# Pacing of the indirect row scatters in the GpSimd program of the first-layer routing stage (`route2`)

A Trainium2 kernel in raw Bass, reviewed for correctness before it was run.

## The reference

~~~python
import numpy as np
import jax
import jax.numpy as jnp
def _softmax(x, axis=-1):
    return jax.nn.softmax(x, axis=axis)
def _gelu(x):
    return jax.nn.gelu(x, approximate=True)
def _silu(x):
    return jax.nn.silu(x)
def _sigmoid(x):
    return jax.nn.sigmoid(x)
def _layernorm(x, axis=-1, eps=1e-05):
    m = jnp.mean(x, axis=axis, keepdims=True)
    v = jnp.var(x, axis=axis, keepdims=True)
    return (x - m) / jnp.sqrt(v + eps)
def _scatter_add(tgt, idx, src, axis=0):
    return tgt.at[idx].add(src)
def _segment_sum(src, seg, n):
    return jax.ops.segment_sum(src, seg, n)
kernel_name = 'mk_seq_preln_d2_jaxref_r8_b7c2e4'
def setup_inputs(seed: int=0):
    np.random.seed(seed)
    _w = jnp.asarray
    def _L0_attn_setup():
        import jax, jax.numpy as jnp
        import numpy as np
        B, T = (4, 256)
        D_MODEL = 128
        N_HEADS = 8
        HEAD_DIM = 32
        KV_LRANK = 64
        def _orthogonalize_per_head(w):
            chunks = w.reshape(N_HEADS, HEAD_DIM, D_MODEL)
            def ns(m):
                A = m @ m.T
                Bm = 1.5 * jnp.eye(HEAD_DIM, dtype=m.dtype) - 0.5 * A
                return Bm @ m
            return jax.vmap(ns)(chunks).reshape(w.shape)
        key = jax.random.key(seed)
        ks = jax.random.split(key, 6)
        def lin(k, out_dim, in_dim):
            bound = 1.0 / np.sqrt(in_dim)
            return jax.random.uniform(k, (out_dim, in_dim), jnp.float32, -bound, bound)
        Wq = _orthogonalize_per_head(lin(ks[0], N_HEADS * HEAD_DIM, D_MODEL))
        return {'x': jax.random.normal(ks[1], (B, T, D_MODEL), jnp.float32), 'Wq': Wq, 'Wkv_down': lin(ks[2], KV_LRANK, D_MODEL), 'Wk_up': lin(ks[3], N_HEADS * HEAD_DIM, KV_LRANK), 'Wv_up': lin(ks[4], N_HEADS * HEAD_DIM, KV_LRANK), 'Wo': lin(ks[5], D_MODEL, N_HEADS * HEAD_DIM)}
    _L0_attn_in = _L0_attn_setup()
    def _L0_ffn_setup():
        import jax, jax.numpy as jnp
        import numpy as np
        B, S, D, E, F = (2, 128, 128, 14, 256)
        key = jax.random.key(seed)
        k0, k1, k2, k3 = jax.random.split(key, 4)
        h = jax.random.normal(k0, (B, S, D), jnp.float32)
        gate_w = jax.random.normal(k1, (E, D), jnp.float32) * 0.02
        w1 = jax.random.normal(k2, (E, D, F), jnp.float32) * (1.0 / np.sqrt(D).astype(np.float32))
        b1 = jnp.zeros((E, F), jnp.float32)
        w2 = jax.random.normal(k3, (E, F, D), jnp.float32) * (1.0 / np.sqrt(F).astype(np.float32))
        b2 = jnp.zeros((E, D), jnp.float32)
        return {'h': h, 'gate_w': gate_w, 'w1': w1, 'b1': b1, 'w2': w2, 'b2': b2}
    _L0_ffn_in = _L0_ffn_setup()
    def _L1_attn_setup():
        import jax, jax.numpy as jnp
        import numpy as np
        D_MODEL = 128
        N_HEADS = 16
        HEAD_DIM = D_MODEL // N_HEADS
        EPS = 1e-06
        def _feature_map(t):
            return jax.nn.relu(t) + EPS
        key = jax.random.key(seed)
        ks = jax.random.split(key, 5)
        b, s = (2, 256)
        x = jax.random.normal(ks[0], (b, s, D_MODEL), dtype=jnp.float32)
        scale = 1.0 / np.sqrt(D_MODEL)
        Wq = jax.random.normal(ks[1], (D_MODEL, D_MODEL), dtype=jnp.float32) * scale
        Wk = jax.random.normal(ks[2], (D_MODEL, D_MODEL), dtype=jnp.float32) * scale
        Wv = jax.random.normal(ks[3], (D_MODEL, D_MODEL), dtype=jnp.float32) * scale
        Wo = jax.random.normal(ks[4], (D_MODEL, D_MODEL), dtype=jnp.float32) * scale
        return {'x': x, 'Wq': Wq, 'Wk': Wk, 'Wv': Wv, 'Wo': Wo}
    _L1_attn_in = _L1_attn_setup()
    def _L1_ffn_setup():
        import math
        import jax, jax.numpy as jnp
        import numpy as np
        D_MODEL = 128
        D_FF = 512
        N_EXPERTS = 8
        CAPACITY_FACTOR = 1.25
        L, B = (64, 8)
        def _route(tokens, router_w):
            T = tokens.shape[0]
            E = router_w.shape[0]
            capacity = int(math.ceil(T / E * CAPACITY_FACTOR))
            logits = tokens @ router_w.T
            probs = jax.nn.softmax(logits, axis=-1)
            top1_idx = jnp.argmax(probs, axis=-1)
            top1_prob = jnp.max(probs, axis=-1)
            order = jnp.lexsort((-top1_prob, top1_idx))
            sorted_e = top1_idx[order]
            counts = jnp.bincount(top1_idx, length=E)
            start = jnp.cumsum(counts) - counts
            pos_in_group = jnp.arange(T) - start[sorted_e]
            keep_sorted = pos_in_group < capacity
            keep = jnp.zeros((T,), bool).at[order].set(keep_sorted)
            return jnp.where(keep, top1_idx, 0).astype(jnp.int32)
        key = jax.random.key(seed)
        ks = jax.random.split(key, 6)
        s_in = 1.0 / math.sqrt(D_MODEL)
        s_ff = 1.0 / math.sqrt(D_FF)
        return {'x': jax.random.normal(ks[0], (L, B, D_MODEL), dtype=jnp.float32), 'router_w': jax.random.uniform(ks[1], (N_EXPERTS, D_MODEL), minval=-s_in, maxval=s_in), 'W1': jax.random.uniform(ks[2], (N_EXPERTS, D_MODEL, D_FF), minval=-s_in, maxval=s_in), 'b1': jax.random.uniform(ks[3], (N_EXPERTS, D_FF), minval=-s_in, maxval=s_in), 'W2': jax.random.uniform(ks[4], (N_EXPERTS, D_FF, D_MODEL), minval=-s_ff, maxval=s_ff), 'b2': jax.random.uniform(ks[5], (N_EXPERTS, D_MODEL), minval=-s_ff, maxval=s_ff)}
    _L1_ffn_in = _L1_ffn_setup()
    _d = {'L0_attn_x': _L0_attn_in['x'], 'L0_attn_Wq': _L0_attn_in['Wq'], 'L0_attn_Wkv_down': _L0_attn_in['Wkv_down'], 'L0_attn_Wk_up': _L0_attn_in['Wk_up'], 'L0_attn_Wv_up': _L0_attn_in['Wv_up'], 'L0_attn_Wo': _L0_attn_in['Wo'], 'L0_ffn_gate_w': _L0_ffn_in['gate_w'], 'L0_ffn_w1': _L0_ffn_in['w1'], 'L0_ffn_b1': _L0_ffn_in['b1'], 'L0_ffn_w2': _L0_ffn_in['w2'], 'L0_ffn_b2': _L0_ffn_in['b2'], 'L1_attn_Wq': _L1_attn_in['Wq'], 'L1_attn_Wk': _L1_attn_in['Wk'], 'L1_attn_Wv': _L1_attn_in['Wv'], 'L1_attn_Wo': _L1_attn_in['Wo'], 'L1_ffn_router_w': _L1_ffn_in['router_w'], 'L1_ffn_W1': _L1_ffn_in['W1'], 'L1_ffn_b1': _L1_ffn_in['b1'], 'L1_ffn_W2': _L1_ffn_in['W2'], 'L1_ffn_b2': _L1_ffn_in['b2']}
    _x0 = _d['L0_attn_x']
    _d['L0_attn_x'] = jax.random.normal(jax.random.fold_in(jax.random.key(seed), 1), (8, 1024, 128), dtype=_x0.dtype)
    del _x0
    return _d
def reference(L0_attn_x, L0_attn_Wq, L0_attn_Wkv_down, L0_attn_Wk_up, L0_attn_Wv_up, L0_attn_Wo, L0_ffn_gate_w, L0_ffn_w1, L0_ffn_b1, L0_ffn_w2, L0_ffn_b2, L1_attn_Wq, L1_attn_Wk, L1_attn_Wv, L1_attn_Wo, L1_ffn_router_w, L1_ffn_W1, L1_ffn_b1, L1_ffn_W2, L1_ffn_b2):
    def _L0_attn_ref(x, Wq, Wkv_down, Wk_up, Wv_up, Wo):
        import jax, jax.numpy as jnp
        import numpy as np
        B, T = (4, 256)
        D_MODEL = 128
        N_HEADS = 8
        HEAD_DIM = 32
        KV_LRANK = 64
        def _orthogonalize_per_head(w):
            chunks = w.reshape(N_HEADS, HEAD_DIM, D_MODEL)
            def ns(m):
                A = m @ m.T
                Bm = 1.5 * jnp.eye(HEAD_DIM, dtype=m.dtype) - 0.5 * A
                return Bm @ m
            return jax.vmap(ns)(chunks).reshape(w.shape)
        b, t, _ = x.shape
        q = (x @ Wq.T).reshape(b, t, N_HEADS, HEAD_DIM)
        kv_latent = x @ Wkv_down.T
        k = (kv_latent @ Wk_up.T).reshape(b, t, N_HEADS, HEAD_DIM)
        v = (kv_latent @ Wv_up.T).reshape(b, t, N_HEADS, HEAD_DIM)
        scale = HEAD_DIM ** (-0.5)
        scores = jnp.einsum('bqhd,bkhd->bhqk', q, k) * scale
        attn = jax.nn.softmax(scores, axis=-1)
        out = jnp.einsum('bhqk,bkhd->bqhd', attn, v)
        out = out.reshape(b, t, N_HEADS * HEAD_DIM)
        return out @ Wo.T
    def _L0_ffn_ref(h, gate_w, w1, b1, w2, b2):
        import jax, jax.numpy as jnp
        import numpy as np
        B, S, D, E, F = (2, 128, 128, 14, 256)
        Bb, Ss, Dd = h.shape
        x = h.reshape(Bb * Ss, Dd)
        logits = x @ gate_w.T
        probs = jax.nn.softmax(logits, axis=-1)
        top2_p, top2_i = jax.lax.top_k(probs, 2)
        w = top2_p / jnp.maximum(top2_p.sum(-1, keepdims=True), 1e-10)
        hh = jnp.einsum('nd,edf->nef', x, w1) + b1
        hh = jax.nn.gelu(hh, approximate=False)
        all_out = jnp.einsum('nef,efd->ned', hh, w2) + b2
        n = jnp.arange(x.shape[0])
        out0 = all_out[n, top2_i[:, 0]]
        out1 = all_out[n, top2_i[:, 1]]
        moe_out = w[:, 0:1] * out0 + w[:, 1:2] * out1
        result = jnp.clip(x + moe_out, -100.0, 100.0).reshape(Bb, Ss, Dd)
        return result
    def _L1_attn_ref(x, Wq, Wk, Wv, Wo):
        import jax, jax.numpy as jnp
        import numpy as np
        D_MODEL = 128
        N_HEADS = 16
        HEAD_DIM = D_MODEL // N_HEADS
        EPS = 1e-06
        def _feature_map(t):
            return jax.nn.relu(t) + EPS
        b, s, _ = x.shape
        q = (x @ Wq.T).reshape(b, s, N_HEADS, HEAD_DIM)
        k = (x @ Wk.T).reshape(b, s, N_HEADS, HEAD_DIM)
        v = (x @ Wv.T).reshape(b, s, N_HEADS, HEAD_DIM)
        q = _feature_map(q).transpose(0, 2, 1, 3)
        k = _feature_map(k).transpose(0, 2, 1, 3)
        v = v.transpose(0, 2, 1, 3)
        kv = jnp.einsum('bhsd,bhsm->bhsdm', k, v)
        kv_cum = jnp.cumsum(kv, axis=2)
        out = jnp.einsum('bhsd,bhsdm->bhsm', q, kv_cum)
        k_cum = jnp.cumsum(k, axis=2)
        z = 1.0 / (jnp.einsum('bhsd,bhsd->bhs', q, k_cum) + EPS)
        out = out * z[..., None]
        out = out.transpose(0, 2, 1, 3).reshape(b, s, D_MODEL)
        return out @ Wo.T
    def _L1_ffn_ref(x, router_w, W1, b1, W2, b2):
        import math
        import jax, jax.numpy as jnp
        import numpy as np
        D_MODEL = 128
        D_FF = 512
        N_EXPERTS = 8
        CAPACITY_FACTOR = 1.25
        L, B = (64, 8)
        def _route(tokens, router_w):
            T = tokens.shape[0]
            E = router_w.shape[0]
            capacity = int(math.ceil(T / E * CAPACITY_FACTOR))
            logits = tokens @ router_w.T
            probs = jax.nn.softmax(logits, axis=-1)
            top1_idx = jnp.argmax(probs, axis=-1)
            top1_prob = jnp.max(probs, axis=-1)
            order = jnp.lexsort((-top1_prob, top1_idx))
            sorted_e = top1_idx[order]
            counts = jnp.bincount(top1_idx, length=E)
            start = jnp.cumsum(counts) - counts
            pos_in_group = jnp.arange(T) - start[sorted_e]
            keep_sorted = pos_in_group < capacity
            keep = jnp.zeros((T,), bool).at[order].set(keep_sorted)
            return jnp.where(keep, top1_idx, 0).astype(jnp.int32)
        Lx, Bx, D = x.shape
        T = Lx * Bx
        E = router_w.shape[0]
        tokens = x.reshape(T, D)
        final_e = _route(tokens, router_w)
        out = jnp.zeros_like(tokens)
        for e in range(E):
            h = jax.nn.relu(tokens @ W1[e] + b1[e])
            y = h @ W2[e] + b2[e]
            out = out + jnp.where((final_e == e)[:, None], y, 0.0)
        return out.reshape(Lx, Bx, D)
    x = L0_attn_x
    x = x + _L0_attn_ref(_layernorm(x, axis=-1), L0_attn_Wq, L0_attn_Wkv_down, L0_attn_Wk_up, L0_attn_Wv_up, L0_attn_Wo)
    x = x + _L0_ffn_ref(_layernorm(x, axis=-1), L0_ffn_gate_w, L0_ffn_w1, L0_ffn_b1, L0_ffn_w2, L0_ffn_b2)
    x = x + _L1_attn_ref(_layernorm(x, axis=-1), L1_attn_Wq, L1_attn_Wk, L1_attn_Wv, L1_attn_Wo)
    x = x + _L1_ffn_ref(_layernorm(x, axis=-1), L1_ffn_router_w, L1_ffn_W1, L1_ffn_b1, L1_ffn_W2, L1_ffn_b2)
    return x
_drawn_inputs = setup_inputs
def setup_inputs(seed=0):
    import zlib
    import numpy as np
    out = dict(_drawn_inputs(seed))
    spreads = {'L0_ffn_b1': (0.0, 0.1), 'L0_ffn_b2': (0.0, 0.1)}
    factors = {'L1_ffn_b1': 5.535, 'L1_ffn_b2': 4.466}
    for name, (base, spread) in spreads.items():
        noise = np.random.default_rng([zlib.crc32(name.encode()), seed]).standard_normal(out[name].shape)
        drawn = base * np.exp(spread * noise) if base else spread * noise
        out[name] = jnp.asarray(drawn.astype(out[name].dtype))
    for name, factor in factors.items():
        out[name] = (out[name] * factor).astype(out[name].dtype)
    return out
~~~

## The kernel before

This version passed the check below.

Parts that the change does not touch are left out, as marked.

~~~python
from contextlib import ExitStack
import concourse.bass as bass
from concourse import mybir
F32 = mybir.dt.float32
BF16 = mybir.dt.bfloat16
F16 = mybir.dt.float16
I32 = mybir.dt.int32
U32 = mybir.dt.uint32
ALU = mybir.AluOpType
ACT = mybir.ActivationFunctionType
AX = mybir.AxisListType
P = 128
B, T, D = 8, 1024, 128
NTOK = B * T
TILES = NTOK // P
G = 4
GT = G * P
GROUPS = TILES // G
H0, DH0, LR = 8, 32, 64
HW0 = H0 * DH0
UNITS = B * H0
KT = T // P
HALF = 512
SCALE = float(DH0) ** -0.5
F16_BOUND = 2.0 ** 12
MAX_UNIT = 2.0 ** 14
# ... lines 27 to 30 left out
BT = 256
REGION = NTOK + BT
LN_EPS = 1e-5
FEAT_EPS = 1e-6
# ... lines 35 to 46 left out
def semaphores(ctx, nc, prefix, odd):
# ... lines 48 to 50 left out
    def sem(name):
        held.append(nc.alloc_semaphore(f"{prefix}_{name}", num=next(ids)))
# ... lines 53 to 76 left out
def project(nc, c, X, x_in, w, q2, k2, v0, ESCALE):
    with ExitStack() as ctx:
        def sb(name, shape, dt=F32):
            return ctx.enter_context(nc.sbuf_tensor(name, shape, dt))
# ... lines 81 to 92 left out
        p_xT = ctx.enter_context(nc.psum_tensor("pj_pxT", [P, GT], F32))
        p_lat = ctx.enter_context(nc.psum_tensor("pj_plat", [P, GT], F32))
        p_qk = ctx.enter_context(nc.psum_tensor("pj_pqk", [P, 4, GT], F32))
        p_v = ctx.enter_context(nc.psum_tensor("pj_pv", [P, G, HW0], F32))
# ... lines 97 to 311 left out
SLOTS = 4
TURN = 5
SCORES = 2 * KT
RING = SCORES + 1
SCORE_BANKS = tuple(i % 3 for i in range(SLOTS * SCORES - 4)) + (0, 1, 0, 2)
MAX_BANKS = tuple(i % 3 for i in range(SLOTS * RING))
def last_use(banks, i):
    return next(d for d in range(1, len(banks)) if banks[i - d] == banks[i])
POOL_SUMS = (1, 2, 3, 4)
HALF_SUM = 5
SUMS = len(POOL_SUMS) + 1
def attend(nc, c, q2, k2, v0, o0, inv0, W0, w, ESCALE, wo, wg, oT):
    with ExitStack() as ctx:
        def sb(name, shape, dt=F32):
            return ctx.enter_context(nc.sbuf_tensor(name, shape, dt))
        sem = semaphores(ctx, nc, "at", True)
        KA, KB = 3 * DH0, 3 * DH0 + 2
        Q = T // 4
# ... lines 330 to 340 left out
        p_s = [ctx.enter_context(nc.psum_tensor(f"p_s{i}", [P, HALF], F32)) for i in range(3)]
        p_m = [ctx.enter_context(nc.psum_tensor(f"p_m{i}", [P, HALF], F32)) for i in range(3)]
        p_o = [ctx.enter_context(nc.psum_tensor(f"p_o{i}", [P, 2, Q], F32)) for i in range(2)]
# ... lines 344 to 354 left out
        LOADS, LAST = 5, UNITS // SLOTS - 1
# ... lines 356 to 402 left out
        def _(sp):
# ... lines 404 to 409 left out
            W = row_width(F0)
# ... lines 411 to 676 left out
def block_table(nc, dve, c, count, experts, blocks, tabs, done, n0):
# ... lines 678 to 682 left out
    R = NTOK // BT
# ... lines 684 to 724 left out
TAIL_STEPS = 2
def tables(ctx, nc, name, choices, experts):
# ... lines 727 to 730 left out
    tabs = {n: ctx.enter_context(nc.sbuf_tensor(f"{name}_{n}", [P, w], F32)) for n, w in wide.items()}
    tabs["over"] = ctx.enter_context(nc.sbuf_tensor(f"{name}_over", [P, slots, experts - 1], F32))
    for n, w in (("row", blocks), ("expert", blocks), ("tail", experts)):
        tabs[n] = ctx.enter_context(nc.sbuf_tensor(f"{name}_{n}", [P, w], I32))
# ... lines 735 to 743 left out
def route2(nc, c, X, XN, GATE, SLOT, tabs, o0, xs, wo, wg, oT):
    with ExitStack() as ctx:
        def sb(name, shape, dt=F32):
            return ctx.enter_context(nc.sbuf_tensor(f"r2_{name}", shape, dt))
        sem = semaphores(ctx, nc, "r2", False)
        def ps(name, shape):
            return ctx.enter_context(nc.psum_tensor(f"r2_{name}", shape, F32))
        ST = KT
        oT = oT + [sb(f"oT{i}", [P, 2, GT]) for i in range(2, 4)]
        slot = [sb(f"slot{i}", [P, ST * 2], I32) for i in range(2)]
        stats, mv = [sb(f"stats{i}", [P, ST, 6]) for i in range(2)], [sb(f"mv{i}", [P, ST, 2]) for i in range(2)]
        rstd, shift = [sb(f"rstd{i}", [P, ST]) for i in range(2)], [sb(f"shift{i}", [P, ST]) for i in range(2)]
        xT = [sb(f"xT{i}", [P, GT]) for i in range(2)]
        top, totals, sums, prob = sb("top", [P, ST]), sb("totals", [P, TILES]), sb("sums", [P, TILES]), sb("prob", [P, ST, E0])
        best, at = sb("best", [P, ST, 8]), sb("at", [P, ST, 8], U32)
        hot, both, placed = sb("hot", [P, 2, ST, E0]), sb("both", [P, ST, E0]), sb("placed", [P, 2, ST, E0])
        now, start, base = sb("now", [P, E0]), sb("start", [P, E0]), sb("base", [P, E0])
        zeros = sb("zeros", [P, BT // P, D])
        p_y, p_xT = [ps(f"p_y{i}", [P, G, D]) for i in range(2)], [ps(f"p_xT{i}", [P, GT]) for i in range(2)]
        p_g, p_pos = ps("p_g", [P, 512]), ps("p_pos", [P, 512])
        gate_ps = p_g[:, 0:ST * E0].rearrange("p (t e) -> p t e", e=E0)
        pos_ps = p_pos[:, 0:(ST + 1) * E0].rearrange("p (t e) -> p t e", e=E0)
        (y_d, x_d, stats_d, var_d, root_d, rstd_d, xn_d, pxT_d, xT_d, gate_d, top_d, shift_d, exp_d,
         choice, best_d, hot_d, pos_d, pos_read, base_d, places, slot_d, gates_d, tabs_d, zeros_d, set_d,
# ... lines 768 to 772 left out
        oT_in = [sem(f"oT_in{i}") for i in range(4)]
        rows_out = [sem(f"rows_out{i}") for i in range(2)]
        block = ctx.enter_context(nc.Block())
        def from_first(eng, sem, value):
# ... lines 777 to 796 left out
        def _(pe):
            def attention(b, i):
                n = 2 * b + i
                if n >= 2:
                    pe.wait_ge(oT_in[n % 4], (n // 4 + (n % 4 >= 2)) * 32)
                from_first(pe, x_d, n - 1)
                for t in range(G):
                    for cc in range(2):
                        mm = nc.tensor.matmul(p_y[i][:, t, :], oT[n % 4][:, cc, t * P:(t + 1) * P], wo[:, cc, :],
                                              start=(cc == 0), stop=(cc == 1))
                mm.then_inc(y_d, 1)
            def turn(b, i):
                pe.wait_ge(xn_d, 2 * b + i + 1)
                from_first(pe, xT_d, 2 * b + i - 1)
                for t in range(G):
                    mm = nc.tensor.transpose(p_xT[i][:, t * P:(t + 1) * P], group_of(XN, 2 * b + i)[:, t, :], c["ident"][:, :])
                mm.then_inc(pxT_d, 1)
            def logits(b, i):
                pe.wait_ge(xT_d, 2 * b + i + 1)
                if i == 0:
                    from_first(pe, shift_d, b)
                for t in range(G):
                    mm = nc.tensor.matmul(gate_ps[:, i * G + t, :], xT[i][:, t * P:(t + 1) * P], wg[:, :], start=True, stop=True)
                mm.then_inc(gate_d, 1)
            def ranks(b):
                pe.wait_ge(hot_d, b + 1)
                pe.wait_ge(set_d, 2)
                from_first(pe, pos_read, b)
                from_first(pe, base_d, b)
                nc.tensor.matmul(pos_ps, c["ident"][:, :], base[:, :].unsqueeze(1).broadcast_to([P, ST + 1, E0]),
                                 start=True, stop=False, skip_group_check=True)
                nc.tensor.matmul(pos_ps[:, 0:ST, :], c["stri"][:, :], both[:, :, :], start=False, stop=False, skip_group_check=True)
                for t in range(ST):
                    mm = nc.tensor.matmul(pos_ps[:, t + 1:ST + 1, :], c["ones"][:, :], both[:, t:t + 1, :].broadcast_to([P, ST - t, E0]),
                                          start=False, stop=(t == ST - 1), skip_group_check=True)
                mm.then_inc(pos_d, 1)
            for b in range(2):
                for i in range(2):
                    attention(b, i)
            for b in range(B):
                for i in range(2):
                    turn(b, i)
                for i in range(2):
                    logits(b, i)
                if b + 2 < B:
                    for i in range(2):
                        attention(b + 2, i)
                ranks(b)
        @block.scalar
        def _(act):
            def roots(b):
                act.wait_ge(var_d, b + 1)
                nc.scalar.activation(rstd[b % 2][:, :], rstd[b % 2][:, :], ACT.Sqrt).then_inc(root_d, 1)
            def normalise(b, i):
                act.wait_ge(rstd_d, 2 * b + 2)
                for t in range(G):
                    last = nc.scalar.activation(group_of(XN, 2 * b + i)[:, t, :], group_of(X, 2 * b + i)[:, t, :], ACT.Identity,
                                                bias=shift[b % 2][:, i * G + t:i * G + t + 1], scale=rstd[b % 2][:, i * G + t:i * G + t + 1])
                last.then_inc(xn_d, 1)
            def copy_turned(b, i):
                act.wait_ge(pxT_d, 2 * b + i + 1)
                from_first(act, gate_d, 2 * b + i - 1)
                nc.scalar.copy(xT[i][:, :], p_xT[i][:, :]).then_inc(xT_d, 1)
            def exponentials(b):
                act.wait_ge(shift_d, b + 1)
                nc.scalar.activation(prob[:, :, :], prob[:, :, :], ACT.Exp).then_inc(exp_d, 1)
            def keep_bests(b):
                act.wait_ge(choice, 2 * b + 2)
                nc.scalar.copy(GATE[:, b * ST * 2:(b + 1) * ST * 2].rearrange("p (t k) -> p t k", k=2), best[:, :, 0:2]).then_inc(gates_d, 1)
            roots(0)
            for i in range(2):
                normalise(0, i)
            for b in range(B):
                for i in range(2):
                    copy_turned(b, i)
                exponentials(b)
                if b + 1 < B:
                    roots(b + 1)
                    for i in range(2):
                        normalise(b + 1, i)
                keep_bests(b)
            act.wait_ge(tabs_d, 1 + TAIL_STEPS)
            zero_tails(act, xs, lambda e: zeros[:, :, :], tabs, range(E0 // 2, E0), E0, tails_out[1])
            act.wait_ge(tails_out[1], (E0 - E0 // 2) * 16)
        @block.vector
        def _(dve):
            def add_attention(b, i):
                n, k = 2 * b + i, b % 2
                dve.wait_ge(y_d, n + 1)
                nc.vector.tensor_tensor(group_of(X, n), group_of(X, n), p_y[i][:, :, :], ALU.add).then_inc(x_d, 1)
                dve.wait_ge(x_d, n + 1)
                for t in range(G):
                    last = nc.vector.bn_stats(stats[k][:, i * G + t, :], group_of(X, n)[:, t, :])
                last.then_inc(stats_d, 1)
                dve.wait_ge(stats_d, 2 * n + 1)
                for t in range(G):
                    last = nc.vector.bn_aggr(mv[k][:, i * G + t, :], stats[k][:, i * G + t, :])
                last.then_inc(stats_d, 1)
                if i == 1:
                    dve.wait_ge(stats_d, 2 * n + 2)
                    from_first(dve, xn_d, 2 * b - 2)
                    nc.vector.tensor_scalar(rstd[k][:, :], mv[k][:, :, 1], LN_EPS, None, ALU.add).then_inc(var_d, 1)
            def scales(b):
                k = b % 2
                dve.wait_ge(root_d, b + 1)
                nc.vector.reciprocal(rstd[k][:, :], rstd[k][:, :]).then_inc(rstd_d, 1)
                dve.wait_ge(rstd_d, 2 * b + 1)
                nc.vector.scalar_tensor_tensor(out=shift[k][:, :], in0=mv[k][:, :, 0], scalar=-1.0, in1=rstd[k][:, :],
                                               op0=ALU.mult, op1=ALU.mult).then_inc(rstd_d, 1)
            def shift_logits(b):
                dve.wait_ge(gate_d, 2 * b + 2)
                nc.vector.tensor_reduce(top[:, :], gate_ps, AX.X, ALU.max).then_inc(top_d, 1)
                dve.wait_ge(top_d, b + 1)
                nc.vector.tensor_tensor(prob[:, :, :], gate_ps, top[:, :].unsqueeze(2).broadcast_to([P, ST, E0]),
                                        ALU.subtract).then_inc(shift_d, 1)
            def best_two(b):
                dve.wait_ge(exp_d, b + 1)
                from_first(dve, gates_d, b)
                for t in range(ST):
                    last = nc.vector.max(best[:, t, :], prob[:, t, :])
                last.then_inc(choice, 1)
                nc.vector.tensor_reduce(totals[:, b * ST:(b + 1) * ST], prob[:, :, :], AX.X, ALU.add).then_inc(choice, 1)
            def find_experts(b):
                dve.wait_ge(choice, 2 * b + 1)
                for t in range(ST):
                    last = nc.vector.max_index(at[:, t, :], best[:, t, :], prob[:, t, :])
                last.then_inc(best_d, 1)
            def mark_experts(b):
                dve.wait_ge(best_d, 2 * b + 1)
                for k in range(2):
                    last = nc.vector.scalar_tensor_tensor(out=hot[:, k, :, :], in0=at[:, :, k].unsqueeze(2).broadcast_to([P, ST, E0]), scalar=1.0,
                                                          in1=c["iota"][:, 0:E0].unsqueeze(1).broadcast_to([P, ST, E0]),
                                                          op0=ALU.mult, op1=ALU.is_equal)
                last.then_inc(best_d, 1)
                dve.wait_ge(best_d, 2 * b + 2)
                from_first(dve, pos_d, b)
                nc.vector.tensor_tensor(both[:, :, :], hot[:, 0, :, :], hot[:, 1, :, :], ALU.add).then_inc(hot_d, 1)
            def find_slots(b):
                dve.wait_ge(pos_d, b + 1)
                nc.vector.tensor_tensor(placed[:, :, :, :], hot[:, :, :, :],
                                        pos_ps[:, 0:ST, :].unsqueeze(1).broadcast_to([P, 2, ST, E0]), ALU.mult).then_inc(pos_read, 1)
                nc.vector.tensor_copy(base[:, :], pos_ps[:, ST, :]).then_inc(base_d, 1)
                dve.wait_ge(pos_read, b + 1)
                nc.vector.tensor_reduce(tabs["slotf"][:, b * ST * 2:(b + 1) * ST * 2].rearrange("p (t k) -> p k t", k=2), placed[:, :, :, :],
                                        AX.X, ALU.add).then_inc(places, 1)
            def gates():
                pairs = GATE[:, :].rearrange("p (t k) -> p t k", k=2)
                dve.wait_ge(gates_d, B)
                dve.wait_ge(choice, 2 * B)
                nc.vector.reciprocal(totals[:, :], totals[:, :]).then_inc(gates_d, 1)
                dve.wait_ge(gates_d, B + 1)
                nc.vector.tensor_tensor(pairs, pairs, totals[:, :].unsqueeze(2).broadcast_to([P, TILES, 2]), ALU.mult).then_inc(gates_d, 1)
                dve.wait_ge(gates_d, B + 2)
                nc.vector.tensor_tensor(sums[:, :], pairs[:, :, 0], pairs[:, :, 1], ALU.add).then_inc(gates_d, 1)
                dve.wait_ge(gates_d, B + 3)
                nc.vector.tensor_scalar(sums[:, :], sums[:, :], 1e-10, None, ALU.max).then_inc(gates_d, 1)
                dve.wait_ge(gates_d, B + 4)
                nc.vector.reciprocal(sums[:, :], sums[:, :]).then_inc(gates_d, 1)
                dve.wait_ge(gates_d, B + 5)
                nc.vector.tensor_tensor(pairs, pairs, sums[:, :].unsqueeze(2).broadcast_to([P, TILES, 2]), ALU.mult)
            nc.vector.tensor_scalar(start[:, :], c["iota"][:, 0:E0], float(REGION), None, ALU.mult).then_inc(set_d, 1)
            nc.vector.tensor_scalar(base[:, :], c["iota"][:, 0:E0], float(REGION), None, ALU.mult).then_inc(set_d, 1)
            nc.vector.memset(zeros[:, :, :], 0.0).then_inc(zeros_d, 1)
            for i in range(2):
                add_attention(0, i)
            scales(0)
            for i in range(2):
                add_attention(1, i)
            for b in range(B):
                shift_logits(b)
                best_two(b)
                if b + 1 < B:
                    scales(b + 1)
                find_experts(b)
                mark_experts(b)
                if b + 2 < B:
                    for i in range(2):
                        add_attention(b + 2, i)
                if b == B - 1:
                    gates()
                find_slots(b)
            dve.wait_ge(set_d, 2)
            dve.wait_ge(base_d, B)
            nc.vector.tensor_tensor(now[:, :], base[:, :], start[:, :], ALU.subtract).then_inc(tabs_d, 1)
            dve.wait_ge(tabs_d, 1)
            block_table(nc, dve, c, now[:, :], E0, blocks_of(2, E0), tabs, tabs_d, 1)
            dve.wait_ge(places, B)
            dve.wait_ge(slot_d, B)
            find_rows(nc, dve, tabs, E0, SLOT[:, :], found)
        @block.gpsimd
        def _(pool):
            for b in range(B):
                pool.wait_ge(places, b + 1)
                if b >= 2:
                    pool.wait_ge(rows_out[b % 2], b // 2 * ST * 2 * 16)
                nc.gpsimd.tensor_copy(slot[b % 2][:, :], tabs["slotf"][:, b * ST * 2:(b + 1) * ST * 2]).then_inc(slot_d, 1)
                apart(pool, slot_d, b + 1, passed)
                for i in range(2):
                    for t in range(G):
                        for k in range(2):
                            n = (i * G + t) * 2 + k
                            pool.indirect_dma_start(xs[:, :], bass.IndirectOffsetOnAxis(ap=slot[b % 2][:, n:n + 1], axis=0),
                                                    group_of(XN, 2 * b + i)[:, t, :], None).then_inc(rows_out[b % 2], 16)
            for i in range(2):
                pool.wait_ge(rows_out[i], B // 2 * ST * 2 * 16)
def experts(nc, c, name, odd, E, F, act_fn, tabs, blocks, surplus, weights, xs, ys, named):
    with ExitStack() as ctx:
        def sb(n, shape, dt=F32):
            return ctx.enter_context(nc.sbuf_tensor(f"{name}_{n}", shape, dt))
        sem = semaphores(ctx, nc, name, odd)
        def ps(n, shape):
            return ctx.enter_context(nc.psum_tensor(f"{name}_{n}", shape, F32))
        AHEAD = 4
        NF, NT = F // P, BT // P
        W = row_width(F)
        wb = [sb(f"w{i}", [P, W + D]) for i in range(AHEAD)]
        w1, b1 = [t[:, 0:F] for t in wb], [t[:, F:F + NF] for t in wb]
        w2 = [t[:, F + NF:W].rearrange("p (f d) -> p f d", f=NF) for t in wb]
        b2 = [t[:, W:W + D] for t in wb]
        xb = [sb(f"xb{i}", [P, NT, D + named * (D + 1)]) for i in range(AHEAD)]
        row_of = [sb(f"row_of{i}", [P, NT], I32) for i in range(AHEAD)]
        y = [sb(f"y{i}", [P, NT, D]) for i in range(AHEAD)]
        xT = [sb(f"xT{i}", [P, BT]) for i in range(2)]
        h = [sb(f"h{i}", [P, NF, BT]) for i in range(2)]
        p_xT = [ps(f"p_xT{i}", [P, 512]) for i in range(2)]
        p_h = [ps(f"p_h{i}", [P, max(NF, 2), BT]) for i in range(2)]
        p_y = [ps(f"p_y{i}", [P, 512]) for i in range(2)]
        rows_in = [sem(f"rows_in{i}") for i in range(AHEAD)]
        y_out = [sem(f"y_out{i}") for i in range(AHEAD)]
        pxT_d, xT_d, ph_d, h_d, py_d, plus_d, y_d, sent, taken, passed = (
            sem(n) for n in ("pxT", "xT", "ph", "h", "py", "plus", "y", "sent", "taken", "passed"))
        PH0 = PY0 = 2
        Y0 = SENT0 = AHEAD
        block = ctx.enter_context(nc.Block())
        def turn(pe, j, s, q):
            pe.wait_ge(rows_in[s], (q + 1) * 16)
            for t in range(NT):
                mm = nc.tensor.transpose(p_xT[s % 2][:, t * P:(t + 1) * P], xb[s][:, t, 0:D], c["ident"][:, :])
            mm.then_inc(pxT_d, 1)
        def hidden(pe, j, s, q):
            pe.wait_ge(taken, j + 1)
            pe.wait_ge(xT_d, j + 1)
            for f in range(NF):
                mm = nc.tensor.matmul(p_h[s % 2][:, f, :], w1[s][:, f * P:(f + 1) * P], xT[s % 2][:, :], start=True, stop=True)
            mm.then_inc(ph_d, 1)
        def outputs(pe, j, s, q):
            pe.wait_ge(h_d, j + 1)
            pe.wait_ge(y_d, Y0 + j - 1)
            for t in range(NT):
                for f in range(NF):
                    mm = nc.tensor.matmul(p_y[s % 2][:, t * P:(t + 1) * P], h[s % 2][:, f, t * P:(t + 1) * P], w2[s][:, f, :],
                                          start=(f == 0), stop=(f == NF - 1))
            mm.then_inc(py_d, 1)
        def copy_turned(dve, j, s, q):
            dve.wait_ge(pxT_d, j + 1)
            dve.wait_ge(ph_d, PH0 + j - 1)
            nc.vector.tensor_copy(xT[s % 2][:, :], p_xT[s % 2][:, 0:BT]).then_inc(xT_d, 1)
        def activate(act, j, s, q):
            act.wait_ge(ph_d, PH0 + j + 1)
            act.wait_ge(py_d, PY0 + j - 1)
            for f in range(NF):
                last = nc.scalar.activation(h[s % 2][:, f, :], p_h[s % 2][:, f, :], act_fn, bias=b1[s][:, f:f + 1])
            last.then_inc(h_d, 1)
        def add_bias(dve, j, s, q):
            apart(dve, sent, SENT0 + j - AHEAD + 1, passed)
            out_of = p_y[s % 2][:, 0:BT].rearrange("p (t d) -> p t d", t=NT)
            if named:
                dve.wait_ge(rows_in[s], (q + 1) * 16)
                dve.wait_ge(taken, j + 1)
                nc.vector.tensor_copy(row_of[s][:, :], xb[s][:, :, D])
                nc.vector.tensor_tensor(y[s][:, :, :], xb[s][:, :, D + 1:2 * D + 1],
                                        b2[s].unsqueeze(1).broadcast_to([P, NT, D]), ALU.add).then_inc(plus_d, 1)
                apart(dve, py_d, PY0 + j + 1, passed)
                dve.wait_ge(plus_d, j + 1)
                nc.vector.tensor_tensor(y[s][:, :, :], out_of, y[s][:, :, :], ALU.add).then_inc(y_d, 1)
            else:
                dve.wait_ge(py_d, PY0 + j + 1)
                nc.vector.tensor_tensor(y[s][:, :, :], out_of, b2[s].unsqueeze(1).broadcast_to([P, NT, D]), ALU.add).then_inc(y_d, 1)
        def load(sp, j, s, q):
            row = sp.value_load(tabs["row"][0:1, bass.ds(j, 1)], min_val=0, max_val=E * REGION + surplus * BT - BT)
            sp.dma_start(xb[s][:, :, :], xs[bass.ds(row, BT), :].rearrange("(p t) d -> p t d", p=P)).then_inc(rows_in[s], 16)
        def turned(sp, j, s, q):
            apart(sp, pxT_d, j + 1, passed)
        def used(sp, j, s, q):
            apart(sp, y_d, Y0 + j + 1, passed)
        def take(eng, j, s, q):
            e = eng.value_load(tabs["expert"][0:1, bass.ds(j, 1)], min_val=0, max_val=E - 1)
            if not (isinstance(j, int) and j < AHEAD):
                apart(eng, y_d, Y0 + j - AHEAD + 1, passed)
            eng.tensor_copy(wb[s][:, :], weights[:, bass.ds(e, 1), :].rearrange("p o w -> p (o w)")).then_inc(taken, 1)
        def store(eng, j, s, q):
            if named:
                apart(eng, y_d, Y0 + j + 1, passed)
                for t in range(NT):
                    eng.indirect_dma_start(ys[:, :], bass.IndirectOffsetOnAxis(ap=row_of[s][:, t:t + 1], axis=0),
                                           y[s][:, t, :], None, bounds_check=NTOK - 1, oob_is_err=False).then_inc(y_out[s], 16)
            else:
                eng.dma_start(ys[bass.ds(j * BT, BT), :].rearrange("(p t) d -> p t d", p=P), y[s][:, :, :]).then_inc(y_out[s], 16)
        def stored(eng, j, s, q):
            apart(eng, y_out[s], (q + 1) * (16 * NT if named else 16), sent)
        def steps(eng, first, end, *parts):
            def step(r, k):
                for offset, part in parts:
                    m = k + offset
                    part(eng, r * AHEAD + m, m % AHEAD, r + m // AHEAD)
            rounds = (end - first) // AHEAD
            with eng.Fori(0, rounds) as r:
                for k in range(first, first + AHEAD):
                    step(r, k)
            for k in range(first + rounds * AHEAD, end):
                step(0, k)
        @block.sync
        def _(sp):
            for s in range(AHEAD):
                load(sp, s, s, 0)
            if named:
                steps(sp, 0, blocks - AHEAD, (0, used), (AHEAD, load))
            else:
                turned(sp, 0, 0, 0)
                load(sp, AHEAD, 0, 1)
                steps(sp, 1, blocks - AHEAD, (0, turned), (AHEAD, load), (-1, used), (-1, store))
                for j in range(blocks - AHEAD - 1, blocks):
                    used(sp, j, j % AHEAD, j // AHEAD)
                    store(sp, j, j % AHEAD, j // AHEAD)
        @block.gpsimd
        def _(pool):
            pool.sem_inc(sent, SENT0)
            if named:
                store(pool, 0, 0, 0)
                store(pool, 1, 1, 0)
                steps(pool, 2, blocks, (0, store), (-2, stored))
                for j in (blocks - 2, blocks - 1):
                    stored(pool, j, j % AHEAD, j // AHEAD)
            else:
                for j in range(AHEAD):
                    take(pool, j, j, 0)
                steps(pool, 0, blocks - AHEAD, (AHEAD, take), (0, stored))
                for j in range(blocks - AHEAD, blocks):
                    stored(pool, j, j % AHEAD, j // AHEAD)
        @block.tensor
        def _(pe):
            pe.sem_inc(py_d, PY0)
            pe.sem_inc(ph_d, PH0)
            turn(pe, 0, 0, 0)
            hidden(pe, 0, 0, 0)
            turn(pe, 1, 1, 0)
            steps(pe, 1, blocks - 1, (0, hidden), (1, turn), (-1, outputs))
            hidden(pe, blocks - 1, (blocks - 1) % AHEAD, (blocks - 1) // AHEAD)
            for j in (blocks - 2, blocks - 1):
                outputs(pe, j, j % AHEAD, j // AHEAD)
        @block.scalar
        def _(act):
            steps(act, 0, blocks, (0, activate))
        @block.vector
        def _(dve):
            dve.sem_inc(y_d, Y0)
            if named:
                for j in range(AHEAD):
                    take(dve, j, j, 0)
            copy_turned(dve, 0, 0, 0)
            copy_turned(dve, 1, 1, 0)
            if named:
                steps(dve, 1, blocks - AHEAD + 1, (1, copy_turned), (-1, add_bias), (AHEAD - 1, take))
                for j in range(blocks - AHEAD + 1, blocks + 1):
                    if j + 1 < blocks:
                        copy_turned(dve, j + 1, (j + 1) % AHEAD, (j + 1) // AHEAD)
                    add_bias(dve, j - 1, (j - 1) % AHEAD, (j - 1) // AHEAD)
            else:
                steps(dve, 1, blocks - 1, (1, copy_turned), (-1, add_bias))
                for j in (blocks - 2, blocks - 1):
                    add_bias(dve, j, j % AHEAD, j // AHEAD)
def linear(nc, c, X, XN, GATE, SLOT, BESTP, HOT, W1, w, ys):
    with ExitStack() as ctx:
        def sb(name, shape, dt=F32):
            return ctx.enter_context(nc.sbuf_tensor(f"ln_{name}", shape, dt))
        sem = semaphores(ctx, nc, "ln", False)
        def ps(name, shape):
            return ctx.enter_context(nc.psum_tensor(f"ln_{name}", shape, F32))
        wqkv, wo, wr = sb("wqkv", [P, 3 * D]), sb("wo", [P, D]), sb("wr", [P, E1])
        slot = [sb(f"slot{i}", [P, G * 2], I32) for i in range(2)]
        rows = [sb(f"rows{i}", [P, G * 2, D]) for i in range(2)]
        moe = sb("moe", [P, G, D])
        stats, mv, rstd, shift, xn, xT = ({k: sb(f"{n}_{k}", shape) for k in "ac"} for n, shape in (
            ("stats", [P, G, 6]), ("mv", [P, G, 2]), ("rstd", [P, G]), ("shift", [P, G]), ("xn", [P, G, D]), ("xT", [P, GT])))
        qk = [sb(f"qk{i}", [P, 2 * D]) for i in range(2)]
        v1 = [sb(f"v1_{i}", [P, D + 1]) for i in range(2)]
        qT = [sb(f"qT{i}", [P, P]) for i in range(2)]
        kv = [sb(f"kv{i}", [P, KV1 + D]) for i in range(2)]
        raw, state = sb("raw", [P, D + 1]), sb("state", [P, D + H1])
        own_head = sb("own_head", [P, D + H1])
        prod = sb("prod", [P, KV1 + D])
        num, den = sb("num", [P, D]), sb("den", [P, H1])
        o, oT = sb("o", [P, G, D]), sb("oT", [P, GT])
        top, total = sb("top", [P, G]), sb("total", [P, G])
        shifted, prob, rank = (sb(n, [P, G, E1]) for n in ("shifted", "prob", "rank"))
        order, first = sb("order", [P, E1]), sb("first", [P, G])
        eps = sb("eps", [P, 1])
        p_T, p_qkv = ps("p_T", [P, 512]), ps("p_qkv", [P, 512])
        p_cum = ps("p_cum", [P, 3, 512])
        p_prev, p_st, p_y = ps("p_prev", [P, 512]), ps("p_st", [P, 512]), ps("p_y", [P, G, D])
        S = {n: sem(n) for n in (
            "w_in", "ones", "mask", "x_a", "x_c", "stats_a", "stats_c", "root_a", "root_c",
# ... lines 1199 to 1230 left out
        def _(sp):
            for dst, src in ((wqkv, w["WqkvT"]), (wo, w["Wo1T"]), (wr, w["routerT"])):
                sp.dma_start(dst[:, :], src).then_inc(S["w_in"], 16)
            W = row_width(F1)
# ... lines 1235 to 1484 left out
        def _(dve):
# ... lines 1486 to 1581 left out
            ROUTER = 5
# ... lines 1583 to 1611 left out
BITS = 27
def capacity(nc, c, X, XN, BESTP, HOT, tabs, xs):
    with ExitStack() as ctx:
        def sb(name, shape, dt=F32):
            return ctx.enter_context(nc.sbuf_tensor(f"cp_{name}", shape, dt))
        sem = semaphores(ctx, nc, "cp", True)
        ET = [P, E1, TILES]
# ... lines 1619 to 1621 left out
        SPLIT = P // E1
        PER = NTOK // SPLIT
# ... lines 1624 to 1628 left out
        R = 4
# ... lines 1630 to 1632 left out
        p_count = ctx.enter_context(nc.psum_tensor("cp_p_count", [P, 512], F32))
        p_turned = ctx.enter_context(nc.psum_tensor("cp_p_turned", [P, E1 // 2, P], F32))
        p_rank = ctx.enter_context(nc.psum_tensor("cp_p_rank", [P, E1, TILES], F32))
        p_tiles = ctx.enter_context(nc.psum_tensor("cp_p_tiles", [P, E1, TILES], F32))
# ... lines 1637 to 1640 left out
        tokens_d, sent, masks_d = sem("tokens"), sem("sent"), sem("masks")
        rows_out = [sem(f"rows_out{s}") for s in range(R)]
        SENT0, OWN = R, 6
        block = ctx.enter_context(nc.Block())
# ... lines 1645 to 1747 left out
        def _(pool):
            def scatter(r, s):
                apart(pool, copied, r * R + s + 1, passed)
                for t in range(G):
                    pool.indirect_dma_start(xs[:, :], bass.IndirectOffsetOnAxis(ap=slot[s][:, t:t + 1], axis=0),
                                            xn[s][:, t, :], None).then_inc(rows_out[s], 16)
            def scattered(r, s):
                apart(pool, rows_out[s], (r + 1) * G * 16, sent)
            def within(out, keys, width, last):
                for base, coef, mult in ((0, -SPLIT, 1), (last, SPLIT, -1)):
# ... lines 1758 to 1781 left out
def program(nc, a, out, upto=99):
    with ExitStack() as ctx:
        def sb(n, shape, dt=F32):
            return ctx.enter_context(nc.sbuf_tensor(n, shape, dt))
        def dram(n, shape, dt=F32):
            return nc.dram_tensor(n, shape, dt, kind="Internal").ap()
        c = {n: sb(f"c_{n}", [P, P]) for n in ("ident", "tri", "stri", "ones", "iota")}
        X = sb("X", [P, TILES * D])
        WALL = sb("WALL", [P, max(E0 * (row_width(F0) + D), E1 * (row_width(F1) + D))])
        W0 = WALL[:, 0:E0 * (row_width(F0) + D)].rearrange("p (e w) -> p e w", e=E0)
        W1 = WALL[:, 0:E1 * (row_width(F1) + D)].rearrange("p (e w) -> p e w", e=E1)
        GATE, SLOT = sb("GATE", [P, TILES * 2]), sb("SLOT", [P, TILES * 2], I32)
        q2, k2 = dram("q2", [2, UNITS, DH0, T], F16), dram("k2", [2, UNITS, DH0, T], F16)
        ESCALE = sb("ESCALE", [P, 1])
# ... lines 1796 to 1801 left out
        BESTP, HOT = sb("BESTP", [P, TILES]), sb("HOT", [P, E1, TILES])
# ... lines 1803 to 1808 left out
        XN = sb("XN", [P, TILES * D])
# ... lines 1810 to 1819 left out
def layout(d):
    import numpy as np
    t = lambda a: np.ascontiguousarray(np.swapaxes(a, -1, -2))
    def expert_rows(w1, b1, w2):
        E = w1.shape[0]
# ... lines 1825 to 1833 left out
def kernel(**inputs):
# ... lines 1835 to 1839 left out
    a = {k: nc.dram_tensor(f"in_{k}", v.shape, mybir.dt.from_np(v.dtype), kind="ExternalInput").ap()
         for k, v in arrays.items()}
    out = nc.dram_tensor("out_0", (B, T, D), F32, kind="ExternalOutput").ap()
# ... lines 1843 to 1846 left out
~~~

## The change

The GpSimd program of `route2` scatters the normalised token rows into the expert regions of `xs`, sixteen indirect DMAs per batch. The change paces that issue. From the third scatter of a batch on, the queue waits on the batch's completion semaphore `rows_out[b % 2]`, so that only a couple of scatters are outstanding while the others are prepared. The batch-level waits that protect the two `slot` buffers and end the block stay as they were.

~~~diff
--- before.py
+++ after.py
@@ -994,8 +994,10 @@
                 for i in range(2):
                     for t in range(G):
                         for k in range(2):
                             n = (i * G + t) * 2 + k
+                            if n >= 2:
+                                pool.wait_ge(rows_out[b % 2], (b // 2 * ST * 2 + n - 1) * 16)
                             pool.indirect_dma_start(xs[:, :], bass.IndirectOffsetOnAxis(ap=slot[b % 2][:, n:n + 1], axis=0),
                                                     group_of(XN, 2 * b + i)[:, t, :], None).then_inc(rows_out[b % 2], 16)
             for i in range(2):
                 pool.wait_ge(rows_out[i], B // 2 * ST * 2 * 16)
~~~

## The check

The check is the build for the chip, then a run in the instruction-level simulator with its race detector on. The run must end, and the outputs must be finite and agree with the reference within bounds. The ways it can end:

A. it passes
B. a data race: two accesses to the same memory (SBUF, PSUM or DRAM) that nothing orders, a PSUM bank conflict among them
C. a semaphore race: a wait that different increments can meet, or an increment or clear that is not ordered with a wait and can change what the wait sees
D. deadlock or hang: instructions wait on each other for ever, whether the build finds the cycle, the simulator stops, or the run times out
E. NaN or inf turns up in an output or on the way
F. wrong values: finite, but they differ from the reference by more than the check allows
G. a read of memory that was never written or still holds another tile's data, or an access out of bounds
H. the build refuses the kernel: no space, an operand or instruction that the hardware rules do not allow, or a check of the builder such as low-precision accumulation
I. the chip stops the program with an error

## The review, before the run

**What changed.** Only the Pool program of `route2` has a new line: `pool.wait_ge(rows_out[b % 2], (b // 2 * ST * 2 + n - 1) * 16)` for `n >= 2`. No tile, shape, dtype, address or arithmetic is touched. The risk lies in the new waits.

**Counts.** `ST = KT = 8`, so a batch issues 16 scatters, each adding 16 to `rows_out[b % 2]`. At the wait before scatter `n`, the scatters issued on that semaphore number `b // 2 * 16 + n`. The wait asks for one fewer.
- For b = 0, n = 2: issued 2 (final count 32), wait 16.
- For b = 0, n = 15: issued 15 (240), wait 224.
- For b = 2, n = 2: issued 18 (288), wait 272.

Every target is below what earlier instructions will deliver, so the queue cannot block for ever. The final wait, `B // 2 * ST * 2 * 16` = 1024, equals 4 × 16 × 16.

**Who can satisfy the new wait.** At b = 0, n = 2, scatters 0 and 1 are both in flight on `rows_out[0]` and nothing orders their completions. The value 16 is reached if scatter 0 finishes, if scatter 1 finishes first, or by a mix of their sixteen per-engine increments. The Trainium skill's DMA page ("DMA: Bandwidth & Descriptors") says that two DMAs in flight on one semaphore let a wait for the first pass on the second's early increments. It also says that sharing a queue or engine does not order completion.

The same holds at every later n. At n = 3 the wait for 32 can be met with scatter 2 counted and scatter 0 or 1 still partly open. The shortfall of one DMA carries forward, so no trip after `n >= 2` is exact.

**Contrast with the old waits.** `pool.wait_ge(rows_out[b % 2], b // 2 * ST * 2 * 16)` comes when exactly `b // 2 * 16` scatters have been issued on that semaphore. It therefore needs every outstanding increment and has one way to be met. The final waits are also full counts. Elsewhere, `stored` in `experts` waits for `16 * NT` on a per-slot semaphore, and `scattered` in `capacity` waits for all `G * 16`. The visible DMA waits all take everything outstanding; the new one does not.

**Does any data depend on it?** No.
- `slot[b % 2]` is written by `tensor_copy` and read by the scatters. The write is ordered by `apart(pool, slot_d, b + 1, passed)`, and its reuse at b + 2 by the full-count wait.
- `XN` is written by ScalarE before `xn_d`. The scatters reach it through hot → pos → `places`, and it is not rewritten in this block.
- The `xs` rows are distinct, as before. The zeroed tails were already unordered with the scatters and lie past the counts.

A throttle that passes early would give the same numbers, so wrong values or NaN are unlikely. A detector that judges the wait itself still has an ambiguous wait to report.

**Other checks.**
- A deadlock through slower Pool is closed. DVE waits for `slot_d` only at the end, PE and ACT do not wait on `rows_out`, and Pool needs only `places`.
- `wait_ge` on Pool with an immediate value is already used in this program, so a build refusal is improbable.
- PSUM banks, SBUF space and semaphore numbers are unchanged.

**Least trusted place.** It is the `n - 1` in the new wait: a partial count on a semaphore shared by two or more outstanding DMAs. An exact form would wait for `n * 16` with everything drained, or alternate two semaphores with one scatter outstanding on each. The main escape is a detector that treats DMAs of one GpSimd queue as completing in order, or one that reports only data conflicts.

Chances: A 0.16, B 0.03, C 0.77, D 0.01, E 0.00, F 0.01, G 0.00, H 0.02, I 0.00.

Forecast: C

## The result

The version failed with a semaphore race.

~~~text
SemaphoreRace: Pool (I-19140) waits for semaphore $134 r2_rows_out0 >= 16, which can be met by Pool (I-19134) (incremented it to 16) and also by Pool (I-19137) (incremented it to 32): on hardware the wait may pass after either.
~~~

## The repair

A later version passed the same check. Against the failing version:

~~~diff
--- before.py
+++ after.py
@@ -981,32 +981,33 @@
             dve.wait_ge(tabs_d, 1)
             block_table(nc, dve, c, now[:, :], E0, blocks_of(2, E0), tabs, tabs_d, 1)
             dve.wait_ge(places, B)
             dve.wait_ge(slot_d, B)
             find_rows(nc, dve, tabs, E0, SLOT[:, :], found)
         @block.gpsimd
         def _(pool):
             for b in range(B):
                 pool.wait_ge(places, b + 1)
-                if b >= 2:
-                    pool.wait_ge(rows_out[b % 2], b // 2 * ST * 2 * 16)
+                if b:
+                    for k in range(2):
+                        pool.wait_ge(rows_out[k], b * ST * 16)
                 nc.gpsimd.tensor_copy(slot[b % 2][:, :], tabs["slotf"][:, b * ST * 2:(b + 1) * ST * 2]).then_inc(slot_d, 1)
                 apart(pool, slot_d, b + 1, passed)
                 for i in range(2):
                     for t in range(G):
                         for k in range(2):
                             n = (i * G + t) * 2 + k
-                            if n >= 2:
-                                pool.wait_ge(rows_out[b % 2], (b // 2 * ST * 2 + n - 1) * 16)
+                            if i or t:
+                                pool.wait_ge(rows_out[k], (b * ST + i * G + t) * 16)
                             pool.indirect_dma_start(xs[:, :], bass.IndirectOffsetOnAxis(ap=slot[b % 2][:, n:n + 1], axis=0),
-                                                    group_of(XN, 2 * b + i)[:, t, :], None).then_inc(rows_out[b % 2], 16)
-            for i in range(2):
-                pool.wait_ge(rows_out[i], B // 2 * ST * 2 * 16)
+                                                    group_of(XN, 2 * b + i)[:, t, :], None).then_inc(rows_out[k], 16)
+            for k in range(2):
+                pool.wait_ge(rows_out[k], B * ST * 16)
 def experts(nc, c, name, odd, E, F, act_fn, tabs, blocks, surplus, weights, xs, ys, named):
     with ExitStack() as ctx:
         def sb(n, shape, dt=F32):
             return ctx.enter_context(nc.sbuf_tensor(f"{name}_{n}", shape, dt))
         sem = semaphores(ctx, nc, name, odd)
         def ps(n, shape):
             return ctx.enter_context(nc.psum_tensor(f"{name}_{n}", shape, F32))
         AHEAD = 4
         NF, NT = F // P, BT // P
~~~

## Which parts matter

Each of these was run through the same check:

- only the part of the repair at lines 990 to 991 (from `if b >= 2:`) of the failing version: failed with a semaphore race, as before
- only the part of the repair at lines 998 to 1003 (from `if n >= 2:`) of the failing version: passed the check

## Why

**The lines.** The fault is the added wait together with the unchanged increment:

`pool.wait_ge(rows_out[b % 2], (b // 2 * ST * 2 + n - 1) * 16)`

`.then_inc(rows_out[b % 2], 16)`

All sixteen scatters of a batch count on one semaphore. The wait before scatter `n` asks for one scatter fewer than have been issued on it.

**How the message arises.** The message names `r2_rows_out0 >= 16`. With `ST = 8`, a target of 16 needs `b // 2 * 16 + n - 1 = 1`. That holds only at `b // 2 = 0`, `n = 2`, and `rows_out[0]` makes it b = 0.

By then Pool has issued scatters n = 0 and n = 1, each adding 16 to `rows_out[0]`. Nothing waits between them. The instruction that "incremented it to 16" is therefore n = 0, and the one that took it to 32 is n = 1.

Their completions are not ordered, so either can bring the value to 16. The wait cannot tell which scatter it has seen, and the tool reports exactly that. By the same arithmetic every later trip with `n >= 2` also waits one DMA short, but the report names only the first.

The version before had no such wait. Its batch waits asked for everything issued so far on the semaphore, so only one set of increments could meet them.

**What removes it.** The run with lines 998 to 1003 alone passed. Those lines give each `k` its own semaphore, `then_inc(rows_out[k], 16)`, and wait for `(b * ST + i * G + t) * 16`. Before the scatter (b, i, t, k), exactly `b * 8 + i * 4 + t` scatters have been issued on `rows_out[k]`, so the wait demands all of them. This is a cure: a full count has one way to be met, and the pacing at two outstanding scatters inside a batch becomes real.

The final waits belong to the same part but do not change in value. `B // 2 * ST * 2 * 16` and `B * ST * 16` are both 1024, and each semaphore still receives 64 scatters.

**What does not.** The run with lines 990 to 991 alone failed as before, since the b = 0 wait is untouched. That mixture also could not have got past its first waits at b = 1. It would wait for `rows_out[1] >= 128` before any scatter had been counted on that semaphore (arithmetic; the run is recorded only as a semaphore race).

In the full repair these lines drain both semaphores before every batch after the first. They keep the limit of two across the batch boundary, where `if i or t` skips the wait, and they put the guard on `slot` reuse in one plain place.

The passing part kept the old `if b >= 2` wait instead. At b = 2 it asks for 256 when 256 has been issued on `rows_out[0]`. At b = 3 it asks for 256 on `rows_out[1]`, where batch 2 has already waited for 23 * 16 = 368. Batch b - 1's in-batch waits, which reach `(b * 8 - 1) * 16` on each semaphore, also cover every scatter of batch b - 2. So `slot` reuse stayed ordered, and the check reported no ambiguous wait.

**Not settled.** The runs do not show whether the wait line and the increment line can be separated. Keeping one semaphore and waiting for the full `(b // 2 * ST * 2 + n) * 16` should also be exact, at the price of one scatter in flight from n = 2 on (not run). What the pacing gains in time is not shown.

## On a chip

On a chip the wait could pass while an earlier scatter still had data in flight: the Trainium skill's page "DMA: Bandwidth & Descriptors" says that two DMAs sharing a semaphore can fill a partial count between them. In the code shown, nothing that reads or overwrites data relies on that partial count, since `slot` reuse and the end of the block wait for full counts. The likely harm is only looser pacing; this rests on that page and the visible code, and no chip run is shown.

## The review in hindsight

The review was right. The deciding step was to count scatters issued against the value awaited: "At b = 0, n = 2, scatters 0 and 1 are both in flight on `rows_out[0]` and nothing orders their completions." That is the trip and the semaphore in the tool's message, and the count "For b = 0, n = 2: issued 2 (final count 32), wait 16" gives the value.

Two further steps held up. It separated full-count waits from partial ones, which explains why the old batch waits passed. It also separated the ambiguous wait from the data it might guard, which kept it away from a data race or wrong values.

One of the forms it proposed, to "alternate two semaphores with one scatter outstanding on each", is what the repair does. The other form, `n * 16`, leaves out the batch base: taken literally it is the full count only while `b // 2` is 0. That slip does not touch the forecast.

## What to carry to other kernels

When a wait is added to throttle DMAs, count the DMAs issued on that semaphore before the wait and compare with the target. If the target is below the full issued count but above what earlier waits already secured, and two or more may still be in flight, different completions can meet it, even when all come from one queue. To keep N in flight, use N semaphores in turn and wait for the full count on the one about to be used again; here that passed with two. Then check that each buffer's reuse, and the end of the block, are still covered on every semaphore that counts its DMAs. Here the check reported the ambiguous wait although no data in the visible code depends on it.
